# A change to a kernel

A Trainium2 kernel in Tile for eight cores. Each change is traced through the code before it is run; then its result is given, and at the end why.

## The inputs

From the reference program:

~~~python
kernel_name = 'mk_adj_resnorm_d2_adj_512_f27567'
~~~

The reference program's inputs, by name, type and shape, before any split over the cores:

~~~text
x: bfloat16 [128, 128, 512]
adj: bfloat16 [128, 128, 128]
L0_gnn_W: bfloat16 [512, 1024]
L1_gnn_W1: bfloat16 [1024, 512]
L1_gnn_b1: bfloat16 [1024]
L1_gnn_gamma: bfloat16 [1024]
L1_gnn_beta: bfloat16 [1024]
L1_gnn_W2: bfloat16 [512, 1024]
L1_gnn_b2: bfloat16 [512]
~~~

## The kernel

This version passes the check below.

~~~python
import concourse.bass as bass
import concourse.tile as tile
from concourse import mybir
from concourse import replica_groups as rg
from concourse.libnrt import PhysicalAddress
from contextlib import ExitStack, nullcontext
BF = mybir.dt.bfloat16
F32 = mybir.dt.float32
ALU = mybir.AluOpType
ACTF = mybir.ActivationFunctionType
AX = mybir.AxisListType
ENG = mybir.EngineType
NB = 16
SIZES = (4, 4, 4, 2, 2)
STARTS = tuple(sum(SIZES[:g]) for g in range(len(SIZES)))
NG = len(SIZES)
BATCHES = ((0, 2), (2, 2), (4, 2), (6, 2), (8, 2), (10, 1), (11, 1), (12, 1), (13, 1), (14, 1), (15, 1))
IN_DRAM = 6
P = 128
F = 512
H = 1024
CORES = 8
def input_shard_spec():
    c = ("core_a", "core_b", "hbm")
    return {"x": (c, None, None), "adj": (c, None, None)}
def kernel(tc, ins, outs):
    nc = tc.nc
    x, adj = ins["x"], ins["adj"]
    W, W1, b1 = ins["L0_gnn_W"], ins["L1_gnn_W1"], ins["L1_gnn_b1"]
    gamma, beta = ins["L1_gnn_gamma"], ins["L1_gnn_beta"]
    W2, b2 = ins["L1_gnn_W2"], ins["L1_gnn_b2"]
    out = outs[0]
    pe, dve, act, pool, sp = nc.tensor, nc.vector, nc.scalar, nc.gpsimd, nc.sync
    recv = [nc.dram_tensor(f"recv{i}", [CORES, P, n, F], BF) for i, (_, n) in enumerate(BATCHES[:IN_DRAM])]
    with ExitStack() as es:
        const = es.enter_context(tc.sbuf_pool(name="const", bufs=1))
        work = es.enter_context(tc.sbuf_pool(name="work", bufs=2))
        small = es.enter_context(tc.sbuf_pool(name="small", bufs=4))
        psum = es.enter_context(tc.psum_pool(name="psum", bufs=2))
        def span(g):
            return slice(STARTS[g], STARTS[g] + SIZES[g])
        zero = const.tile([P, F], BF, name="zero")
        dve.memset(zero[:], 0.0)
        ident = const.tile([P, P], BF, name="ident")
        pool.memset(ident[:], 0.0)
        pool.affine_select(out=ident[:], in_=ident[:], compare_op=ALU.not_equal, fill=1.0, base=0, pattern=[[-1, P]], channel_multiplier=1)
        meanw = const.tile([P, 1], BF, name="meanw")
        dve.memset(meanw[:], 1.0 / H)
        ones = const.tile([P, 1], BF, name="ones")
        dve.memset(ones[:], 1.0)
        epsc = const.tile([P, 1], F32, name="epsc")
        dve.memset(epsc[:], 1e-5)
        act.activation(small.tile([P, 1], F32, name="rs")[:], epsc[:], ACTF.Sqrt)
        An = [const.tile([P, SIZES[g], P], BF, name=f"An{g}") for g in range(NG)]
        AT = [const.tile([P, SIZES[g], P], BF, name=f"AT{g}") for g in range(NG)]
        xn = [const.tile([P, SIZES[g], F], BF, name=f"xn{g}") for g in range(NG)]
        xT = [const.tile([P, 4, SIZES[g] * P], BF, name=f"xT{g}") for g in range(NG)]
        WT = const.tile([P, 2, 2, 4, 256], BF, name="WT")
        W1T = const.tile([P, 2, 4, F], BF, name="W1T")
        W2T = const.tile([P, 8, F], BF, name="W2T")
        W2c = W2T
        vec = const.tile([24, P], BF, name="vec")
        b2B = const.tile([P, F], BF, name="b2B")
        xr = x.rearrange("b n f -> (b n) f")
        ar = adj.rearrange("b i j -> (b i) j")
        def rows(g):
            return slice(STARTS[g] * P, (STARTS[g] + SIZES[g]) * P)
        def load_A(eng, g):
            eng.dma_start(out=An[g][:], in_=adj[span(g)].rearrange("b i j -> i b j"))
        def load_AT(g):
            sp.dma_start_transpose(out=AT[g][:].rearrange("j b i -> j (b i)"), in_=ar[rows(g), :])
        def load_x(eng, g):
            eng.dma_start(out=xn[g][:], in_=x[span(g)].rearrange("b n f -> n b f"))
        def load_xT(g):
            sp.dma_start_transpose(out=xT[g][:], in_=xr[rows(g), :])
        def load_W(ab, oh):
            sp.dma_start_transpose(out=WT[:, ab, oh], in_=W[oh * 256 : (oh + 1) * 256, ab * F : (ab + 1) * F])
        def load_xT0(half):
            cols = slice(half * 2 * P, (half + 1) * 2 * P)
            sp.dma_start_transpose(out=xT[0][:, :, cols], in_=xr[cols, :])
        load_xT0(0)
        load_W(0, 0)
        load_xT0(1)
        load_A(sp, 0)
        load_W(0, 1)
        load_x(sp, 0)
        load_W(1, 0)
        load_W(1, 1)
        load_AT(0)
        load_A(sp, 1)
        load_xT(1)
        load_x(sp, 1)
        load_AT(1)
        for i, v in enumerate((b1, gamma, beta)):
            sp.dma_start(out=vec[i * 8 : (i + 1) * 8, :], in_=v.rearrange("(k p) -> k p", p=P))
        sp.dma_start(out=b2B[:], in_=b2[:].unsqueeze(0).to_broadcast([P, F]))
        for i in range(2):
            sp.dma_start_transpose(out=W1T[:, i], in_=W1[i * F : (i + 1) * F, :])
        sp.dma_start_transpose(out=W2T[:], in_=W2[:, :])
        for g in range(2, NG):
            load_A(sp, g)
            load_AT(g)
            load_xT(g)
            load_x(sp, g)
        def mm(o, l, r, start, stop):
            pe.matmul(o, l, r, start=start, stop=stop, skip_group_check=True)
        def warm(n):
            for i in range(n):
                wp = psum.tile([P, F], F32, tag="z", name="wp")
                mm(wp[:], zero[:, 0:P], zero[:], True, True)
        def vectors():
            vp = psum.tile([P, 24], BF, tag="tr", name="vp")
            pe.transpose(vp[:], vec[:], ident[0:24, 0:24])
            b1f = const.tile([P, 8], F32, name="b1f")
            act.copy(b1f[:], vp[:, 0:8])
            gaf = const.tile([P, 8], F32, name="gaf")
            act.copy(gaf[:], vp[:, 8:16])
            gb = const.tile([P, 8, 2], BF, name="gb")
            act.mul(gb[:, :, 0], vp[:, 8:16], 1.0 / H)
            act.copy(gb[:, :, 1], vp[:, 16:24])
            act.mul(b2B[:], b2B[:], 0.5)
            return b1f, gaf, gb
        def weights2(done):
            cp = psum.tile([P, 4, 2], F32, tag="y", name="cp")
            for q in range(4):
                for k in range(8):
                    mm(cp[:, q, :], W2T[:, k, q * P : (q + 1) * P], gb[:, k, :], k == 0, k == 7)
            cols = const.tile([P, 4, 2], BF, name="cols")
            act.copy(cols[:], cp[:])
            w2g = work.tile([P, 2, F], F32, name="w2g", bufs=1)
            with tc.issue_after(last_relu[-1].ins):
                for k in (6, 7):
                    act.mul(w2g[:, k - 6, :], W2T[:, k, :], gaf[:, k : k + 1])
            yield
            mp = psum.tile([P, F], F32, tag="y", name="mp")
            for q in range(4):
                mm(mp[:, q * P : (q + 1) * P], cols[:, q, 0:1].to_broadcast([P, P]), ident[:], True, True)
            mpf = const.tile([P, F], F32, name="mpf")
            act.copy(mpf[:], mp[:])
            for k in range(8):
                if k >= 6:
                    pool.tensor_tensor(W2c[:, k, :], w2g[:, k - 6, :], mpf[:], ALU.subtract)
                else:
                    dve.scalar_tensor_tensor(W2c[:, k, :], W2T[:, k, :], gaf[:, k : k + 1], mp[:], ALU.mult, ALU.subtract)
            bp = psum.tile([P, F], F32, tag="y", name="bp")
            for q in range(4):
                mm(bp[:, q * P : (q + 1) * P], cols[:, q, 1:2].to_broadcast([P, P]), ident[:], True, True)
            b2g = const.tile([P, F], BF, name="b2g")
            act.copy(b2g[:], bp[:])
            done.append(b2g)
            yield
        def prep(g, ATn, PT):
            n = SIZES[g]
            early = g < 2
            eng = dve
            deg = small.tile([P, n], F32, name="deg")
            Hn = work.tile([P, n, P], BF, name="Hn")
            HT = work.tile([P, n, P], BF, name="HT")
            ddeg = work.tile([P, n, P], BF, name="ddeg", bufs=1)
            ddn = work.tile([P, n, P], BF, name="ddn")
            def diag_deg(sums):
                dve.tensor_scalar(deg[:], sums, 1e-6, None, ALU.max)
                dve.reciprocal(deg[:], deg[:])
                for b in range(n):
                    eng.tensor_scalar(ddeg[:, b, :], ident[:], deg[:, b : b + 1], None, ALU.mult)
            def scaled_A():
                ap = psum.tile([P, n, P], F32, tag="tr", name="ap")
                for b in range(n):
                    mm(ap[:, b, :], An[g][:, b, :], ddeg[:, b, :], True, True)
                ATn[g] = work.tile([P, n, P], BF, name="ATn")
                act.copy(ATn[g][:], ap[:])
            if early:
                dve.tensor_reduce(deg[:], An[g][:], AX.X, ALU.add)
                diag_deg(deg[:])
                yield
                scaled_A()
            behind = tc.issue_after(last[-1].ins) if g in (1, 2) else nullcontext()
            with behind:
                dve.tensor_scalar(Hn[:], An[g][:], 0.0, None, ALU.not_equal)
                dve.tensor_scalar(HT[:], AT[g][:], 0.0, None, ALU.not_equal)
            yield
            dp = psum.tile([P, 3, n], F32, tag="tr", name="dp")
            for b in range(n):
                if not early:
                    mm(dp[:, 0, b : b + 1], AT[g][:, b, :], ones[:], True, True)
                mm(dp[:, 1, b : b + 1], Hn[:, b, :], ones[:], True, True)
                mm(dp[:, 2, b : b + 1], HT[:, b, :], AT[g][:, b, 0:1], True, True)
            with tc.high_priority():
                if not early:
                    diag_deg(dp[:, 0, :])
                rbe = small.tile([P, n], F32, name="rbe")
                dve.tensor_scalar(rbe[:], dp[:, 1, :], 1.0, None, ALU.max)
                dve.reciprocal(rbe[:], rbe[:])
                rdn = small.tile([P, n], F32, name="rdn")
                dve.tensor_scalar(rdn[:], dp[:, 2, :], 1e-37, None, ALU.max)
                dve.reciprocal(rdn[:], rdn[:])
                dve.scalar_tensor_tensor(rdn[:], dp[:, 2, :], 0.0, rdn[:], ALU.is_gt, ALU.mult)
                for b in range(n):
                    eng.tensor_scalar(ddn[:, b, :], ident[:], rdn[:, b : b + 1], None, ALU.mult)
            yield
            if not early:
                scaled_A()
            hp = psum.tile([P, n, P], F32, tag="tr", name="hp")
            for b in range(n):
                mm(hp[:, b, :], Hn[:, b, :], ddn[:, b, :], True, True)
            HTD = work.tile([P, n, P], BF, name="HTD")
            for b in range(n):
                act.mul(HTD[:, b, :], hp[:, b, :], rbe[:, b : b + 1])
            yield
            gp = psum.tile([P, n, P], F32, tag="tr", name="gp")
            for b in range(n):
                mm(gp[:, b, :], HT[:, b, :], HTD[:, b, :], True, True)
            PT[g] = work.tile([P, n, P], BF, name="PT", bufs=3)
            act.copy(PT[g][:], gp[:])
            yield
        def layer_norm(dst, s):
            st = small.tile([P, 6], F32, name="st")
            dve.bn_stats(st[:], s)
            mv = small.tile([P, 2], F32, name="mv")
            dve.bn_aggr(mv[:], st[:])
            rs = small.tile([P, 1], F32, name="rs")
            act.activation(rs[:], mv[:, 1:2], ACTF.Sqrt, bias=epsc[:])
            dve.reciprocal(rs[:], rs[:])
            dve.tensor_scalar(dst, s, mv[:, 0:1], rs[:], ALU.subtract, ALU.mult)
        def agg(g, b, ATn):
            tp = psum.tile([P, 4, P], F32, tag="tr", name="tp")
            for k in range(4):
                mm(tp[:, k, :], xn[g][:, b, k * P : (k + 1) * P], ATn[:, b, :], True, True)
            aT = work.tile([P, 4, P], BF, name="aT", bufs=4)
            act.copy(aT[:], tp[:])
            return aT
        def dense0_x(g, b, op, oh):
            for k in range(4):
                mm(op[:].rearrange("n (h o) -> n h o", h=2)[:, oh], xT[g][:, k, b * P : (b + 1) * P], WT[:, 0, oh, k, :], k == 0 and oh.start == 0, False)
        def dense0_a(b, aT, op, oh):
            for k in range(4):
                mm(op[:].rearrange("n (h o) -> n h o", h=2)[:, oh], aT[:, k, :], WT[:, 1, oh, k, :], False, k == 3)
        def finish0(g, b, op, x1, x1h):
            s = work.tile([P, F], BF, name="s")
            last.append(dve.scalar_tensor_tensor(s[:], op[:], 0.0, xn[g][:, b, :], ALU.max, ALU.add))
            layer_norm(x1[:, b, :], s[:])
            pool.tensor_tensor(x1h[:, b, :], x1[:, b, :], b2B[:], ALU.add)
        whole = slice(0, 2)
        last_relu = []
        last = []
        def project(b, x1, PT, pxT):
            tp = psum.tile([P, 4, P], F32, tag="tr", name="tp")
            for k in range(4):
                mm(tp[:, k, :], x1[:, b, k * P : (k + 1) * P], PT[:, b, :], True, True)
            act.copy(pxT[:, :, b, :], tp[:])
        def hidden(h, n, pxT, rT, ts):
            qT = ts[1]
            zp = psum.tile([P, n * P], F32, tag="z", name="zp")
            for k in range(4):
                mm(zp[:], W1T[:, h // 4, k, h % 4 * P : (h % 4 + 1) * P], pxT[:, k].rearrange("d b n -> d (b n)"), k == 0, k == 3)
            last_relu.append(act.activation(rT[:, h, :], zp[:], ACTF.Relu, bias=b1f[:, h : h + 1]))
            adder = pool if n == 4 else dve
            if h % 2:
                act.square(qT[:, h, :], rT[:, h, :])
            else:
                dve.tensor_tensor(qT[:, h, :], rT[:, h, :], rT[:, h, :], ALU.mult)
            if h % 2:
                adder.tensor_tensor(ts[0][:, h // 2, :], rT[:, h - 1, :], rT[:, h, :], ALU.add)
                dve.tensor_tensor(qT[:, h // 2, :], qT[:, h - 1, :], qT[:, h, :], ALU.add)
            if h % 4 == 3:
                for t, eng in zip(ts, (adder, dve)):
                    eng.tensor_tensor(t[:, h // 2, :], t[:, h // 2, :], t[:, h // 2 - 1, :], ALU.add)
            if h == 7:
                for t, eng in zip(ts, (adder, dve)):
                    eng.tensor_tensor(t[:, 0, :], t[:, 1, :], t[:, 3, :], ALU.add)
        def stats_mm(g, ts):
            n = SIZES[g]
            sq = psum.tile([P, 2, n], F32, tag="tr", name="sq")
            for i in range(2):
                for b in range(n):
                    mm(sq[:, i, b : b + 1], ts[i][:, 0, b * P : (b + 1) * P], meanw[:], True, True)
            m2 = small.tile([P, n], F32, name="m2")
            act.square(m2[:], sq[:, 0, :])
            var = small.tile([P, n], F32, name="var")
            dve.tensor_tensor(var[:], sq[:, 1, :], m2[:], ALU.subtract)
            dve.tensor_scalar(var[:], var[:], 0.0, None, ALU.max)
            rs = small.tile([P, n], F32, name="rs2")
            act.activation(rs[:], var[:], ACTF.Sqrt, bias=epsc[:])
            dve.reciprocal(rs[:], rs[:])
            return rs
        def second(b, rT, mid):
            yp = psum.tile([P, F], F32, tag="y", name="yp")
            for h in range(8):
                mm(yp[:], rT[:, h, b * P : (b + 1) * P], W2c[:, h, :], h == 0, h == 7)
                if h + 1 in mid:
                    mid[h + 1]()
            return yp
        def scale2(b, yp, rs):
            t = work.tile([P, F], BF, name="t")
            dve.scalar_tensor_tensor(t[:], yp[:], rs[:, b : b + 1], b2g[:], ALU.mult, ALU.add)
            return t
        def finish2(b, t, PT, x1h, o):
            fp = psum.tile([P, F], F32, tag="o", name="fp")
            mm(fp[:], PT[:, b, :], t[:], True, True)
            s = work.tile([P, F], BF, name="s2")
            dve.scalar_tensor_tensor(s[:], x1h[:, b, :], 2.0, fp[:], ALU.mult, ALU.add)
            layer_norm(o, s[:])
        land = [const.tile([P, CORES - 1, n, F], BF, name=f"land{i}") for i, (_, n) in enumerate(BATCHES[IN_DRAM:])]
        places = [t[:] for t in recv + land]
        with tc.collective(replica_groups=[list(range(CORES))], shared_outs=places, sems=len(BATCHES)) as cc:
            def phys(arm, r):
                return PhysicalAddress.from_phys(
                    rg.logical_to_physical_core_id(arm.logical - arm.logical % CORES + r, arm.node_id_4), node_id=arm.node_id_4
                )
            def exchange(i, o):
                first, count = BATCHES[i]
                if i < IN_DRAM:
                    buf = recv[i][1:].rearrange("r p k f -> p r k f")
                else:
                    buf = land[i - IN_DRAM][:]
                for arm in tc.SwitchCoreId([ENG.Pool, ENG.SP]):
                    r = arm.logical % CORES
                    root = phys(arm, 0)
                    if r:
                        cc.remote_dma(
                            recv[i][r] if i < IN_DRAM else buf[:, r - 1],
                            o[:],
                            remote_sem=cc.sems[i],
                            pid=root.pnc,
                            routing_id=root.rid,
                            dma_engine_mask=rg.get_dma_mask_from_physical(arm.pa.phys, root.phys),
                        )
                        continue
                    n = sum(
                        bin(rg.get_dma_mask_from_physical(phys(arm, q).phys, root.phys)).count("1") for q in range(1, CORES)
                    )
                    acquired = recv[i][1:] if i < IN_DRAM else buf
                    cc.wait_entry_barrier(synchronizes=[acquired])
                    sp.dma_start(out=out[first : first + count].rearrange("k p f -> p k f"), in_=o[:])
                    cc.wait_inc(cc.sems[i], n, acquire=[acquired])
                    rest = out.rearrange("(r i) p f -> r i p f", i=NB)[1:, first : first + count]
                    for k in range(count):
                        sp.dma_start(out=rest[:, k].rearrange("r p f -> p r f"), in_=buf[:, :, k])
            x1, x1h, ATn, PT, pxT, rT, rs, ts = ({} for _ in range(8))
            def begin0(g):
                n = SIZES[g]
                x1[g] = work.tile([P, n, F], BF, name="x1")
                x1h[g] = work.tile([P, n, F], BF, name="x1h", bufs=3)
                pxT[g] = work.tile([P, 4, n, P], BF, name="pxT")
            aTs = {}
            def ahead(g, b):
                if b == 0:
                    begin0(g)
                aTs[g, b] = agg(g, b, ATn[g])
            def L0(graphs, nxt, fill):
                for (g, b), n in zip(graphs, graphs[1:] + [nxt]):
                    op = psum.tile([P, F], F32, tag="o", name="op")
                    dense0_x(g, b, op, whole)
                    if n:
                        ahead(*n)
                    fill()
                    dense0_a(b, aTs.pop((g, b)), op, whole)
                    finish0(g, b, op, x1[g], x1h[g])
                    fill()
            def first_L0(ready, fill):
                begin0(0)
                n = SIZES[0]
                op = [psum.tile([P, F], F32, tag="oy"[b // 2], name=f"op{b}") for b in range(n)]
                for b in range(n):
                    dense0_x(0, b, op[b], slice(0, 1))
                for b in range(n):
                    dense0_x(0, b, op[b], slice(1, 2))
                    if b == 1:
                        ready()
                aT = [agg(0, 0, ATn[0]), agg(0, 1, ATn[0])]
                for h in range(2):
                    for b in range(2):
                        dense0_a(b, aT[b], op[b], slice(h, h + 1))
                        if h:
                            finish0(0, b, op[b], x1[0], x1h[0])
                            aT.append(agg(0, b + 2, ATn[0]))
                            fill()
                for b in range(2, n):
                    dense0_a(b, aT[b], op[b], whole)
                    finish0(0, b, op[b], x1[0], x1h[0])
                    fill()
            def HID(g, at):
                n = SIZES[g]
                rT[g] = work.tile([P, 8, n * P], BF, name="rT")
                qT = work.tile([P, 8, n * P], BF, name="qT", bufs=1)
                ts[g] = [work.tile([P, 4, n * P], BF, name="tr", bufs=1), qT]
                for h in range(8):
                    hidden(h, n, pxT[g], rT[g], ts[g])
                    if h in at:
                        at[h]()
            def norm(g):
                def f():
                    rs[g] = stats_mm(g, ts[g])
                return f
            os_, leave = {}, []
            def send():
                for f in leave:
                    f()
                leave.clear()
            pend = []
            def close():
                if not pend:
                    return
                g, b, t = pend.pop()
                i = STARTS[g] + b
                (batch,) = [k for k, (f, n) in enumerate(BATCHES) if f <= i < f + n]
                first, count = BATCHES[batch]
                if i == first:
                    os_[batch] = work.tile([P, count, F], BF, name=f"o{count}", bufs=4 if count == 1 else 2)
                finish2(b, t, PT[g], x1h[g], os_[batch][:, i - first, :])
                if i == first + count - 1:
                    leave.append(lambda: exchange(batch, os_[batch]))
            def Y(g, b, mid={}, after=lambda: None):
                yp = second(b, rT[g], mid)
                if g not in rs:
                    norm(g)()
                with tc.high_priority():
                    t = scale2(b, yp, rs[g])
                after()
                close()
                pend.append((g, b, t))
            def pairs(g, sl=slice(0, None)):
                return [(g, b) for b in range(SIZES[g])][sl]
            def proj(g, b):
                return lambda: project(b, x1[g], PT[g], pxT[g])
            preps = [prep(g, ATn, PT) for g in range(NG)]
            def step(*gs):
                def f():
                    for g in gs:
                        next(preps[g], None)
                return f
            with tc.manual_schedule(engines={ENG.PE, ENG.Pool}):
                def run(*fs):
                    def f():
                        for h in fs:
                            h()
                    return f
                def turns(*fs):
                    it = iter(fs)
                    return lambda: next(it, lambda: None)()
                vecs = []
                nothing = lambda: None
                def run(*fs):
                    def f():
                        for h in fs:
                            h()
                    return f
                def turns(*fs):
                    it = iter(fs)
                    return lambda: next(it, lambda: None)()
                got, b2s = [], []
                nothing = lambda: None
                step(0)()
                warm(9)
                first_L0(
                    step(0),
                    turns(run(step(0), step(1)), step(1), nothing, run(step(0), lambda: ahead(1, 0))),
                )
                got = []
                L0(
                    pairs(1, slice(0, 3)),
                    (1, 3),
                    turns(
                        step(0, 1),
                        lambda: got.append(vectors()),
                        proj(0, 0),
                        proj(0, 1),
                        proj(0, 2),
                        proj(0, 3),
                    ),
                )
                b1f, gaf, gb = got[0]
                w2 = weights2(b2s)
                HID(0, {0: step(1), 1: step(2), 2: lambda: next(w2), 3: step(1, 2), 5: lambda: next(w2), 6: step(2)})
                (b2g,) = b2s
                L0([(1, 3), (2, 0)], (2, 1), turns(nothing, step(2)))
                Y(0, 0, after=proj(1, 0))
                Y(0, 1, after=proj(1, 1))
                Y(0, 2, after=run(proj(1, 2), proj(1, 3)))
                Y(0, 3, after=send)
                HID(1, {0: close, 2: send})
                L0(pairs(2, slice(1, 4)), None, turns(nothing, step(3, 4), nothing, step(3, 4)))
                norm(1)()
                Y(1, 0, after=proj(2, 0))
                Y(1, 1, after=run(proj(2, 1), step(3)))
                Y(1, 2, after=run(proj(2, 2), proj(2, 3)))
                Y(1, 3, after=send)
                HID(2, {0: close, 1: step(4), 2: send, 4: step(3), 6: lambda: ahead(3, 0)})
                L0(pairs(3), None, turns(nothing, step(4)))
                Y(2, 0, {5: proj(3, 0)})
                Y(2, 1, {5: proj(3, 1)})
                HID(3, {0: close, 3: send, 6: lambda: ahead(4, 0)})
                L0(pairs(4), None, nothing)
                norm(3)()
                Y(2, 2, {5: proj(4, 0)})
                Y(2, 3, {5: proj(4, 1)}, send)
                HID(4, {0: run(close, send)})
                Y(3, 0)
                Y(3, 1)
                send()
                norm(4)()
                Y(4, 0, {6: close})
                send()
                Y(4, 1, {6: close})
                send()
                close()
                send()
~~~

## The check

Each version is built for the chip and then run in the instruction-level simulator with its race detector on. The run must end, and the outputs must be finite and agree with the reference within bounds. A version can fail by a data race, a semaphore race, a deadlock, NaN or inf, wrong values, a read of memory that it has not written, or a refusal by the build. The simulator fills memory that was never written with NaN and refuses most reads of bytes that still belong to an earlier tile. Tile gives a tile its slot at its first write; tiles of one tag take their slots in the order in which the code first writes them, while other ready work may be reordered; a deadlock over slots is found when the kernel is built. The race detector takes semaphore waits and drains, with what follows from them, as order. Queue order serves between TensorE's matmuls and transposes, except in the row-tile case below; on another engine it does not order a compute instruction's write after an earlier compute instruction's read, whatever the distance. It also counts as data races, when nothing orders them, two engines on one PSUM bank and 32-partition quadrant, reads included; two matmuls from different row tiles of one tiling mode into one bank and quadrant; and two Pool instructions in which different Q7 cores both read or both write the same 16 partitions, the cores being counted from each operand's start partition. A wait on an engine's compute instruction covers its earlier compute instructions. Most reads of SBUF or PSUM bytes last written under another tensor's name are refused, padding included.

## Change 1, to the kernel above

~~~diff
--- before.py
+++ after.py
@@ -86,6 +86,7 @@
         load_x(sp, 0)
         load_W(1, 0)
         load_W(1, 1)
+        sp.dma_start(out=b2B[:], in_=b2[:].unsqueeze(0).to_broadcast([P, F]))
         load_AT(0)
         load_A(sp, 1)
         load_xT(1)
@@ -93,7 +94,6 @@
         load_AT(1)
         for i, v in enumerate((b1, gamma, beta)):
             sp.dma_start(out=vec[i * 8 : (i + 1) * 8, :], in_=v.rearrange("(k p) -> k p", p=P))
-        sp.dma_start(out=b2B[:], in_=b2[:].unsqueeze(0).to_broadcast([P, F]))
         for i in range(2):
             sp.dma_start_transpose(out=W1T[:, i], in_=W1[i * F : (i + 1) * F, :])
         sp.dma_start_transpose(out=W2T[:], in_=W2[:, :])
@@ -118,7 +118,6 @@
             gb = const.tile([P, 8, 2], BF, name="gb")
             act.mul(gb[:, :, 0], vp[:, 8:16], 1.0 / H)
             act.copy(gb[:, :, 1], vp[:, 16:24])
-            act.mul(b2B[:], b2B[:], 0.5)
             return b1f, gaf, gb
         def weights2(done):
             cp = psum.tile([P, 4, 2], F32, tag="y", name="cp")
@@ -200,6 +199,7 @@
             yield
             if not early:
                 scaled_A()
+                yield
             hp = psum.tile([P, n, P], F32, tag="tr", name="hp")
             for b in range(n):
                 mm(hp[:, b, :], Hn[:, b, :], ddn[:, b, :], True, True)
@@ -213,15 +213,16 @@
             PT[g] = work.tile([P, n, P], BF, name="PT", bufs=3)
             act.copy(PT[g][:], gp[:])
             yield
-        def layer_norm(dst, s):
-            st = small.tile([P, 6], F32, name="st")
-            dve.bn_stats(st[:], s)
-            mv = small.tile([P, 2], F32, name="mv")
-            dve.bn_aggr(mv[:], st[:])
+        def layer_norm(dst, s, total):
+            neg = small.tile([P, 1], F32, name="neg")
+            dve.tensor_scalar(neg[:], total[:], -1.0 / F, None, ALU.mult)
+            sq = work.tile([P, F], BF, name="sq", bufs=1)
+            ssq = small.tile([P, 1], F32, name="ssq")
+            act.activation(sq[:], s, ACTF.Square, bias=neg[:], accum_out=ssq[:])
             rs = small.tile([P, 1], F32, name="rs")
-            act.activation(rs[:], mv[:, 1:2], ACTF.Sqrt, bias=epsc[:])
+            act.activation(rs[:], ssq[:], ACTF.Sqrt, bias=epsc[:], scale=1.0 / F)
             dve.reciprocal(rs[:], rs[:])
-            dve.tensor_scalar(dst, s, mv[:, 0:1], rs[:], ALU.subtract, ALU.mult)
+            dve.tensor_scalar(dst, s, neg[:], rs[:], ALU.add, ALU.mult)
         def agg(g, b, ATn):
             tp = psum.tile([P, 4, P], F32, tag="tr", name="tp")
             for k in range(4):
@@ -237,8 +238,12 @@
                 mm(op[:].rearrange("n (h o) -> n h o", h=2)[:, oh], aT[:, k, :], WT[:, 1, oh, k, :], False, k == 3)
         def finish0(g, b, op, x1, x1h):
             s = work.tile([P, F], BF, name="s")
-            last.append(dve.scalar_tensor_tensor(s[:], op[:], 0.0, xn[g][:, b, :], ALU.max, ALU.add))
-            layer_norm(x1[:, b, :], s[:])
+            total = small.tile([P, 1], F32, name="total")
+            last.append(dve.scalar_tensor_tensor(s[:], op[:], 0.0, xn[g][:, b, :], ALU.max, ALU.add, accum_out=total[:]))
+            layer_norm(x1[:, b, :], s[:], total)
+            if g == 0 and b == 0:
+                with tc.issue_after(last[-1].ins):
+                    dve.tensor_scalar(b2B[:], b2B[:], 0.5, None, ALU.mult)
             pool.tensor_tensor(x1h[:, b, :], x1[:, b, :], b2B[:], ALU.add)
         whole = slice(0, 2)
         last_relu = []
@@ -248,6 +253,8 @@
             for k in range(4):
                 mm(tp[:, k, :], x1[:, b, k * P : (k + 1) * P], PT[:, b, :], True, True)
             act.copy(pxT[:, :, b, :], tp[:])
+        def parts(n):
+            return 8 if n == 4 else 6
         def hidden(h, n, pxT, rT, ts):
             qT = ts[1]
             zp = psum.tile([P, n * P], F32, tag="z", name="zp")
@@ -255,33 +262,38 @@
                 mm(zp[:], W1T[:, h // 4, k, h % 4 * P : (h % 4 + 1) * P], pxT[:, k].rearrange("d b n -> d (b n)"), k == 0, k == 3)
             last_relu.append(act.activation(rT[:, h, :], zp[:], ACTF.Relu, bias=b1f[:, h : h + 1]))
             adder = pool if n == 4 else dve
-            if h % 2:
+            if h % 4 == 1:
                 act.square(qT[:, h, :], rT[:, h, :])
             else:
                 dve.tensor_tensor(qT[:, h, :], rT[:, h, :], rT[:, h, :], ALU.mult)
-            if h % 2:
+            if h % 2 and h < parts(n):
                 adder.tensor_tensor(ts[0][:, h // 2, :], rT[:, h - 1, :], rT[:, h, :], ALU.add)
                 dve.tensor_tensor(qT[:, h // 2, :], qT[:, h - 1, :], qT[:, h, :], ALU.add)
             if h % 4 == 3:
                 for t, eng in zip(ts, (adder, dve)):
                     eng.tensor_tensor(t[:, h // 2, :], t[:, h // 2, :], t[:, h // 2 - 1, :], ALU.add)
-            if h == 7:
+            if h == parts(n) - 1:
                 for t, eng in zip(ts, (adder, dve)):
-                    eng.tensor_tensor(t[:, 0, :], t[:, 1, :], t[:, 3, :], ALU.add)
-        def stats_mm(g, ts):
+                    eng.tensor_tensor(t[:, 0, :], t[:, 1, :], t[:, h // 2, :], ALU.add)
+        def stats_mm(g, ts, rT):
             n = SIZES[g]
             sq = psum.tile([P, 2, n], F32, tag="tr", name="sq")
             for i in range(2):
+                full = (rT, ts[1])[i]
+                blocks = [ts[i][:, 0, :]] + [full[:, h, :] for h in range(parts(n), 8)]
                 for b in range(n):
-                    mm(sq[:, i, b : b + 1], ts[i][:, 0, b * P : (b + 1) * P], meanw[:], True, True)
-            m2 = small.tile([P, n], F32, name="m2")
-            act.square(m2[:], sq[:, 0, :])
-            var = small.tile([P, n], F32, name="var")
-            dve.tensor_tensor(var[:], sq[:, 1, :], m2[:], ALU.subtract)
-            dve.tensor_scalar(var[:], var[:], 0.0, None, ALU.max)
-            rs = small.tile([P, n], F32, name="rs2")
-            act.activation(rs[:], var[:], ACTF.Sqrt, bias=epsc[:])
-            dve.reciprocal(rs[:], rs[:])
+                    for k, t in enumerate(blocks):
+                        mm(sq[:, i, b : b + 1], t[:, b * P : (b + 1) * P], meanw[:], k == 0, k == len(blocks) - 1)
+            with tc.high_priority():
+                mean = small.tile([P, n], F32, name="mean")
+                dve.tensor_copy(mean[:], sq[:, 0, :])
+                var = small.tile([P, n], F32, name="var")
+                dve.tensor_tensor(var[:], mean[:], mean[:], ALU.mult)
+                dve.tensor_tensor(var[:], sq[:, 1, :], var[:], ALU.subtract)
+                dve.tensor_scalar(var[:], var[:], 0.0, None, ALU.max)
+                rs = small.tile([P, n], F32, name="rs2")
+                act.activation(rs[:], var[:], ACTF.Sqrt, bias=epsc[:])
+                dve.reciprocal(rs[:], rs[:])
             return rs
         def second(b, rT, mid):
             yp = psum.tile([P, F], F32, tag="y", name="yp")
@@ -298,8 +310,9 @@
             fp = psum.tile([P, F], F32, tag="o", name="fp")
             mm(fp[:], PT[:, b, :], t[:], True, True)
             s = work.tile([P, F], BF, name="s2")
-            dve.scalar_tensor_tensor(s[:], x1h[:, b, :], 2.0, fp[:], ALU.mult, ALU.add)
-            layer_norm(o, s[:])
+            total = small.tile([P, 1], F32, name="total")
+            dve.scalar_tensor_tensor(s[:], x1h[:, b, :], 2.0, fp[:], ALU.mult, ALU.add, accum_out=total[:])
+            layer_norm(o, s[:], total)
         land = [const.tile([P, CORES - 1, n, F], BF, name=f"land{i}") for i, (_, n) in enumerate(BATCHES[IN_DRAM:])]
         places = [t[:] for t in recv + land]
         with tc.collective(replica_groups=[list(range(CORES))], shared_outs=places, sems=len(BATCHES)) as cc:
@@ -390,7 +403,7 @@
                         at[h]()
             def norm(g):
                 def f():
-                    rs[g] = stats_mm(g, ts[g])
+                    rs[g] = stats_mm(g, ts[g], rT[g])
                 return f
             os_, leave = {}, []
             def send():
@@ -454,24 +467,35 @@
                 warm(9)
                 first_L0(
                     step(0),
-                    turns(run(step(0), step(1)), step(1), nothing, run(step(0), lambda: ahead(1, 0))),
+                    turns(run(step(0), step(1)), nothing, step(1), run(step(0), lambda: ahead(1, 0))),
                 )
                 got = []
                 L0(
                     pairs(1, slice(0, 3)),
-                    (1, 3),
+                    None,
                     turns(
-                        step(0, 1),
+                        step(0),
                         lambda: got.append(vectors()),
-                        proj(0, 0),
+                        run(proj(0, 0), step(1)),
                         proj(0, 1),
-                        proj(0, 2),
-                        proj(0, 3),
+                        run(proj(0, 2), proj(0, 3)),
                     ),
                 )
+                ahead(1, 3)
                 b1f, gaf, gb = got[0]
                 w2 = weights2(b2s)
-                HID(0, {0: step(1), 1: step(2), 2: lambda: next(w2), 3: step(1, 2), 5: lambda: next(w2), 6: step(2)})
+                HID(
+                    0,
+                    {
+                        0: run(step(1), step(2)),
+                        1: step(2),
+                        2: lambda: next(w2),
+                        3: step(1),
+                        4: step(2),
+                        5: lambda: next(w2),
+                        6: step(2),
+                    },
+                )
                 (b2g,) = b2s
                 L0([(1, 3), (2, 0)], (2, 1), turns(nothing, step(2)))
                 Y(0, 0, after=proj(1, 0))
@@ -479,26 +503,25 @@
                 Y(0, 2, after=run(proj(1, 2), proj(1, 3)))
                 Y(0, 3, after=send)
                 HID(1, {0: close, 2: send})
-                L0(pairs(2, slice(1, 4)), None, turns(nothing, step(3, 4), nothing, step(3, 4)))
+                L0(pairs(2, slice(1, 4)), None, turns(step(3), step(3, 4), step(4), step(3), step(4)))
                 norm(1)()
                 Y(1, 0, after=proj(2, 0))
                 Y(1, 1, after=run(proj(2, 1), step(3)))
                 Y(1, 2, after=run(proj(2, 2), proj(2, 3)))
                 Y(1, 3, after=send)
-                HID(2, {0: close, 1: step(4), 2: send, 4: step(3), 6: lambda: ahead(3, 0)})
-                L0(pairs(3), None, turns(nothing, step(4)))
-                Y(2, 0, {5: proj(3, 0)})
-                Y(2, 1, {5: proj(3, 1)})
+                HID(2, {0: close, 1: step(4), 2: send, 4: step(3), 5: step(4), 6: lambda: ahead(3, 0)})
+                L0(pairs(3), None, nothing)
+                Y(2, 0, {6: proj(3, 0)})
+                Y(2, 1, {6: proj(3, 1)})
                 HID(3, {0: close, 3: send, 6: lambda: ahead(4, 0)})
                 L0(pairs(4), None, nothing)
                 norm(3)()
                 Y(2, 2, {5: proj(4, 0)})
                 Y(2, 3, {5: proj(4, 1)}, send)
-                HID(4, {0: run(close, send)})
                 Y(3, 0)
-                Y(3, 1)
                 send()
-                norm(4)()
+                HID(4, {0: close, 2: send})
+                Y(3, 1, {4: norm(4)})
                 Y(4, 0, {6: close})
                 send()
                 Y(4, 1, {6: close})
~~~

### Trace

1. Hunks in order.
- `b2B` load moves up the SP list, ahead of `load_AT(0)`; its `act.mul` by 0.5 leaves `vectors()`.
- `prep`: a new `yield` after `scaled_A()` for late graphs, so g=2,3,4 take five steps.
- `layer_norm`: bn_stats gives way to `total`, `neg`, `sq` (work, bufs=1), `ssq`, with `accum_out` on an activation.
- `finish0`, `finish2`: `accum_out=total`; `b2B` is halved on DVE at g=0, b=0.
- `parts(n)`: 8 for n=4, 6 for n=2; `hidden` changes which pair sums are made and when the final sum is taken.
- `stats_mm`: extra blocks from `rT` and `ts[1]`, accumulated in `sq` (PSUM tag "tr"); `m2` becomes `mean`.
- Schedule: `step`, `ahead`, `proj`, `norm`, `HID(4)` are moved.

2. `b2B`. The DMA writes it, then `dve.tensor_scalar(b2B[:], b2B[:], 0.5, ...)` is traced before the first `pool.tensor_tensor(x1h...)`, which follows in the same `finish0`. Tile tracks the dependencies, and source and destination coincide exactly. `last[-1]` was appended three lines earlier. The plain DMA stands among transposes, which the Trainium skill's DMA page says needs nothing special. Closed.

3. `layer_norm`. Is the algebra right? `total` sums s over 512 columns in both callers. `neg = -total/512`, `Square(s + neg)` accumulates into fp32 `ssq`, and `Sqrt(ssq/512 + eps)` is then inverted. `dst = (s + neg) * rs` equals the former result up to rounding. `total`, `neg` and `ssq` are each written whole before being read. Space: const is about 107,300 bytes (land alone 5 × 7,168 = 35,840), work is 95,232 with the new 1,024 for `sq`, and small is near 1.5 KiB. That is about 204,000 against about 212,800, more than 5 KiB clear.

4. Steps for graphs 0 and 1. `step(0)` runs five times: before `first_L0`, at `ready`, in fills 1 and 4, and in the first fill of the next `L0`, which makes `PT[0]`. `proj(0,0)` comes in fill 3, after it. `step(1)` first runs in fill 1 and second in fill 3, so `ATn[1]` exists when `ahead(1, 0)` runs in fill 4. Its third is in the next `L0`, its fourth and fifth in `HID(0)` at 0 and 3; `proj(1,0)` follows later. `ahead(1, 3)` supplies the `aTs` entry popped afterwards. Closed.

5. Steps for graphs 2 to 4, now five each. g=2: `HID(0)` at 0, 1, 4, 6, then the `L0` fill; `ATn[2]` is made at 4, before `ahead(2,0)`. g=3: fills 1, 2, 4, then `Y(1,1)`, then `HID(2)` at 4. g=4: fills 2, 3, 5, then `HID(2)` at 1 and 5. `ahead(3,0)` at 6 finds `ATn[3]`.
`PT` has 3 slots: `PT[4]` takes that of `PT[1]`, whose last read is `finish2` for (1,3), closed at `HID(2)` 0. Can `ddeg` (bufs=1) make a cycle? `ddeg[4]` in fill 3 waits for `scaled_A` of g=3 in fill 4. The PE work between, the dp matmuls and `dense0_a(2,2)`, does not read `ddeg[4]`, and the `dp` readers on DVE before it need only `dp`. No cycle appears.

6. The tail. `Y(3,0)` closes (2,3), so `send()` ships batches 5 and 6. `HID(4)` closes (3,0) at 0 and sends at 2. `rT[4]` takes the slot of `rT[2]`, whose readers end at `Y(2,3)`; `ts[4]` follows `norm(3)`. `norm(4)` inside `Y(3,1)` writes tag "tr", another bank than `yp`, so its `start` does not clear the bits of `yp`. Every index is closed once.

7. `stats_mm`. For n=4, `range(8, 8)` is empty and one block remains. For n=2 there are three blocks: `ts[i][:, 0]` and columns h=6,7. Each column finishes its group before the next `start`, so clearing the bank's bits harms nothing, as the Trainium skill's PSUM page describes: bits are cleared, not data.

8. `hidden` with n=4. h=1,3,5,7 write `ts[0]` rows 0,1,2,3; h=3 adds row 0 into row 1, h=7 adds row 2 into row 3, and then row 0 = row 1 + row 3. All rows are written first.

9. `hidden` with n=2 (g=3, first trip). `ts[3][0]` is a fresh [128, 4, 256] tile of tag "tr", bufs=1, in the slot `ts[2]` used.
- h=1: `h % 2 and h < parts(n)` holds; row 0 is written.
- h=3: row 1 is written, then row 1 += row 0.
- h=5: row 2 is written; `h == parts(n) - 1` holds and row 0 = row 1 + row 2, the sum of h=0..5, which is right.
- h=7: `7 < 6` is false, so the pair sum does not write `ts[0][:, 3, :]`.
Is anything still reading row 3? The unchanged block `if h % 4 == 3:` has no bound on `parts(n)`. At h=7 it runs `eng.tensor_tensor(t[:, 3, :], t[:, 3, :], t[:, 2, :], ALU.add)` for both tiles.
For `qT`, row 3 holds the h=3 square, so that add is useless but defined. For `ts[0]`, row 3 (bytes 1536 to 2047 of the tile) has no earlier writer under this tile; the slot still holds `ts[2]` data there.

10. Does the result matter? `stats_mm` reads only row 0 of `ts[0]`, so the numbers would stay right. The check, however, refuses most reads of bytes that still belong to an earlier tile, and this add's read on DVE is one of them. The read is certain on every schedule, in `HID(3)` and again in `HID(4)`, where row 3 carries no valid write either.

11. Weighing: steps 2 to 8 close, and no race or slot cycle was found. Step 9 does not depend on timing. The forecast is that the simulator stops at the h=7 add of `HID(3)`, on DVE, reading row 3 of the "tr" tile that this tile never wrote.

Verdict before the run: it reads memory that it has not written, or goes out of bounds (chance of passing: 3 in 100).

### Result

The version read memory that it had not written, or went out of bounds.

~~~text
concourse.bass_interp.WorkerFailure: Worker process crashed during simulation: 2 (exit code 1), 3 (exit code 1), 4 (exit code 1), 5 (exit code 1), 6 (exit code 1), 7 (exit code 1)
Worker 2 raised RuntimeError: Attempt to read data for sbuf tensor tr_4657 (id: 298) accessed memory that's potentially conflicting with
- tr_3657 (line 399, id: 257)
(The other workers' errors are in this exception's `raised`, and on stderr.)
~~~

## Trying a fix

Step 9 found this fault: `tr_4657` and `tr_3657`, both from line 399, fit `ts[3][0]` and `ts[2][0]` in the single "tr" slot. The repair must give `if h % 4 == 3:` the bound `h < parts(n)` that its neighbours have; this covers `HID(4)` too.

~~~diff
--- before.py
+++ after.py
@@ -270,5 +270,5 @@
                 adder.tensor_tensor(ts[0][:, h // 2, :], rT[:, h - 1, :], rT[:, h, :], ALU.add)
                 dve.tensor_tensor(qT[:, h // 2, :], qT[:, h - 1, :], qT[:, h, :], ALU.add)
-            if h % 4 == 3:
+            if h % 4 == 3 and h < parts(n):
                 for t, eng in zip(ts, (adder, dve)):
                     eng.tensor_tensor(t[:, h // 2, :], t[:, h // 2, :], t[:, h // 2 - 1, :], ALU.add)
~~~

With n=2 the block runs only at h=3, on written rows 0 and 1, and nothing touches row 3 of `ts[0]` at h=7. With n=4 the bound is 8, so nothing changes. `stats_mm` takes row 0 and columns 6 and 7, so no needed sum is lost. Space and slots stay as they were, and the build already accepted them. What remains is a race or tolerance fault later in the run that the crash hid. Chance of passing: 90 in 100.

The patched version passed the check.

The run confirms that the bound on `if h % 4 == 3:` is enough for this check; the patched version was not run on a chip. The patch cures the read and adds no order. Besides the faulty add into row 3 of `ts[0]`, it gives up only the useless add into row 3 of `qT` for n=2, and keeps the rest of the change, whose hunks no run tested alone. The bound is not the only possible repair: letting the pair sum write row 3 of `ts[0]` at h=7 again would also end the unwritten read, at the price of the work that the change set out to drop.

## Why change 1 failed

The deciding rule is the check's: most reads of SBUF or PSUM bytes last written under another tensor's name are refused, and this add's read on DVE is one of them. Before the change these lines were protected because the pair sum wrote row 3 of `ts[0]` at h=7 for every n.

Only the checker objects: `stats_mm` reads row 0 of `ts[0]`, and columns 6 and 7 come from `rT`, so stale row 3 reaches no output. A chip was not run.

The trace in hindsight. The forecast was right, and step 9 decided it by running h=1, 3, 5 and 7 for n=2. Its byte range holds: 256 BF columns are 512 bytes a row, so row 3 is bytes 1536 to 2047.

The refusal ended the failing run, so step 10's second occurrence, in `HID(4)`, was not reached as a separate failure. The patched version keeps the changes that steps 2 to 8 cleared, and its pass supports those closures in the simulator. No second fault appeared behind the first.

To carry over. When a reduction tree is shortened for some shapes, check that every later level reads only rows that are still written for those shapes. Run a shortened shape by hand through the last trip, even for a row whose result nobody uses.
